# A change to a kernel

A Trainium2 kernel in raw Bass. Each change is traced through the code before it is run; then its result is given, and at the end why.

## The kernel

This version passes the check below. Parts that the changes do not touch are left out, as marked.

~~~python
from contextlib import ExitStack
import numpy as np
import concourse.bass as bass
from concourse import mybir
F32 = mybir.dt.float32
BF16 = mybir.dt.bfloat16
I32 = mybir.dt.int32
ALU = mybir.AluOpType
ACT = mybir.ActivationFunctionType
AX = mybir.AxisListType
P = 128
S, D = 4096, 256
T = S // P
DC = D // P
H, DH = 16, D // 16
VW = 32
EPS = 1e-5
G = 512
# ... lines 19 to 24 left out
FH, FD = 8, 64
INNER = FH * FD
HID = int(D * 4 * 2 / 3)
FC = [(c, min(P, HID - c)) for c in range(0, HID, P)]
DEPTH = 2
WINDOW = 128
QK_SCALE = 8.0
MASKED = -1.0e37
RSQRT_OPS = 13
ROOT_OPS = 11
# ... lines 35 to 52 left out
def rsqrt_guess(pool, out, var, sem, base):
    pool.tensor_scalar(out.bitcast(I32), var.bitcast(I32), -0.5, float(0x5F3759DF),
                       ALU.mult, ALU.add).then_inc(sem, 1)
def rsqrt_rounds(pool, out, var, tmp, sem, base, rounds):
    for k in rounds:
        at = base + 1 + 4 * k
        pool.wait_ge(sem, at)
        pool.tensor_tensor(tmp, out, var, ALU.mult).then_inc(sem, 1)
        pool.wait_ge(sem, at + 1)
        pool.tensor_tensor(tmp, tmp, out, ALU.mult).then_inc(sem, 1)
        pool.wait_ge(sem, at + 2)
        pool.tensor_scalar(tmp, tmp, -0.5, 1.5, ALU.mult, ALU.add).then_inc(sem, 1)
        pool.wait_ge(sem, at + 3)
        pool.tensor_tensor(out, out, tmp, ALU.mult).then_inc(sem, 1)
def newton(dve, out, half, tmp, sem, base):
    dve.wait_ge(sem, base)
    dve.tensor_scalar(out.bitcast(I32), half.bitcast(I32), -0.5, float(0x5F3759DF - (1 << 22) - (1 << 30)),
                      ALU.mult, ALU.add).then_inc(sem, 1)
    for k in range(3):
        at = base + 1 + 3 * k
        dve.wait_ge(sem, at)
        dve.tensor_tensor(tmp, out, half, ALU.mult).then_inc(sem, 1)
        dve.wait_ge(sem, at + 1)
        dve.tensor_tensor(tmp, tmp, out, ALU.mult).then_inc(sem, 1)
        dve.wait_ge(sem, at + 2)
        dve.scalar_tensor_tensor(out=out, in0=tmp, scalar=1.5, in1=out, op0=ALU.add, op1=ALU.mult).then_inc(sem, 1)
# ... lines 79 to 110 left out
HPC = P // DH
PARTS_STORED = 16 * NB
def project_tensors(nc, ctx):
    def sb(name, shape, dt=F32):
        return ctx.enter_context(nc.sbuf_tensor(name, shape, dt))
# ... lines 116 to 122 left out
         "mv": sb("ln_mean_var", [P, T, 2]), "rstd": sb("ln_rstd", [P, T]), "tmp": sb("ln_tmp", [P, T]),
# ... lines 124 to 126 left out
         "parts": [sb(f"part{i}", [P, 2, G], BF16) for i in range(3)],
# ... lines 128 to 130 left out
         "ps": [ctx.enter_context(nc.psum_tensor(f"p1_ps{i}", [P, G], F32)) for i in range(8)]}
# ... lines 132 to 170 left out
def pool_project(pool, t, s, keep):
    sel, y, den, dsq, vaug, parts, r1 = (t[k] for k in ("sel", "y", "den", "dsq", "vaug", "parts", "r1"))
# ... lines 173 to 217 left out
def dve_project(dve, t, s, xload):
    x, stats, mv, den, y, dsq, dd = (t[k] for k in ("x", "stats", "mv", "den", "y", "dsq", "dd"))
    scale, brow, ps, dot_ps = t["scale"], t["brow"], t["ps"], t["dot_ps"]
# ... lines 221 to 294 left out
def act_project(act, t, s):
    x, xT, dsq, y, ps, dot_ps, parts = (t[k] for k in ("x", "xT", "dsq", "y", "ps", "dot_ps", "parts"))
# ... lines 297 to 315 left out
    def squares(k):
# ... lines 317 to 333 left out
        act.activation(t["dd"][:, b, :], ps[2][:, :], ACT.Identity,
                       bias=t["wcol"][:, i * DC + c:i * DC + c + 1]).then_inc(s["dist_base"], 1)
# ... lines 336 to 360 left out
def pe_project(pe, const, t, s):
    x, xT, w, wsq, ps, dot_ps = (t[k] for k in ("x", "xT", "w", "wsq", "ps", "dot_ps"))
# ... lines 363 to 370 left out
    for kc in range(DC):
        mm = pe.matmul(ps[3][:, 0:D], ones[:, :], wsq["v"][:, kc, :], start=(kc == 0), stop=(kc == DC - 1))
# ... lines 373 to 383 left out
    for i in range(T):
# ... lines 385 to 388 left out
        for kc in range(DC):
            mm = pe.matmul(ps[b][:, 0:D], xT[:, kc, i * P:(i + 1) * P], w["v"][:, kc, :],
                           start=(kc == 0), stop=(kc == DC - 1))
        mm.then_inc(s["v_dot"], 1)
    def dots(k):
# ... lines 394 to 400 left out
        for kc in range(DC):
            mm = pe.matmul(dot_ps[k % 4][:, :], w[n][:, kc, c * P:(c + 1) * P], xT[:, kc, g * G:(g + 1) * G],
                           start=(kc == 0), stop=(kc == DC - 1))
        mm.then_inc(s["dot"], 1)
    def x_sums(k):
        g, i, n, c = BLOCKS[k]
        if i == 0 and c == 0:
# ... lines 408 to 412 left out
            for kc in range(DC):
                mm = pe.matmul(ps[2][:, :], ones[:, :], t["xsq_T"][:, kc, :], start=(kc == 0), stop=(kc == DC - 1))
            mm.then_inc(s["x_sums"], 1)
    def norms(k):
# ... lines 417 to 422 left out
        for j in range(4):
            col = (i * 4 + j) * H + c * HPC
            mm = pe.matmul(ps[7][:, col:col + HPC], t["ysq"][:, k % 2, j * P:(j + 1) * P], t["sel"][:, :],
# ... lines 426 to 447 left out
NT = T
# ... lines 449 to 470 left out
def attend_tensors(nc, ctx):
    def sb(name, shape, dt=F32):
        return ctx.enter_context(nc.sbuf_tensor(name, shape, dt))
    def bank(name):
        return ctx.enter_context(nc.psum_tensor(name + "_ps", [P, G], F32))
    return {"kst": [sb(f"k_stack{i}", [P, S], BF16) for i in range(2)],
            "qst": [sb(f"q_stack{i}", [P, P], BF16) for i in range(4)],
            "va": [sb(f"head_values{i}", [P, T, VW]) for i in range(2)],
            "p2": [sb(f"pair{i}", [P, Q2]) for i in range(3)],
            "p4": [sb(f"quad{i}", [P, Q4]) for i in range(3)],
            "p8": [sb(f"oct{i}", [P, Q8]) for i in range(2)],
# ... lines 482 to 488 stand in the diff
            "raw": [sb(f"head_raw{i}", [P, T, DH + 1]) for i in range(2)],
            "rsum": sb("row_sum_inv", [P, T]), "ho": sb("head_out", [P, T, DH]),
            "rot": [bank(f"rotating{i}") for i in range(NROT)],
            "ops": bank("out"), "inv": [bank(f"inverse{i}") for i in range(2)]}
ATTEND_SEMS = """k_loaded0 k_loaded1 q_loaded0 q_loaded1 q_loaded2 q_loaded3 heads_stored consts_set
    filled weighed emptied out_taken
    oct_inv quad_inv pair_inv top top_high top_parts sums_inv normalised denoms last_denoms pairs quads octs"""
# ... lines 496 to 498 left out
def sp_attend(sp, dram, t, s, ffn):
    def load_head(h):
        b = h % 2
        if h >= 2:
            sp.wait_ge(s["filled"], SLOT["S", 8 * NT * (h - 1) - 1] + 1)
            sp.wait_ge(s["weighed"], 8 * NT * (h - 1))
# ... lines 505 to 529 left out
def pe_attend(pe, const, t, s, ffn):
    qst, kst, va, w, pt, oT, ops = (t[k] for k in ("qst", "kst", "va", "w", "pt", "oT", "ops"))
    def bank(use):
        q = SLOT[use]
        if q >= NROT:
            pe.wait_ge(s["emptied"], q - NROT + 1)
        return t["rot"][q % NROT]
    def scores(n, j):
# ... lines 538 to 541 left out
        out = bank(("S", m))
        pe.matmul(out[:, :], qst[n % 4][:, :], kst[h % 2][:, j * G:(j + 1) * G],
                  start=True, stop=True).then_inc(s["filled"], 1)
    def row_of_tops(n):
        out = bank(("M", n))
# ... lines 547 to 553 stand in the diff
            c = 4 * g + j
            pe.matmul(out[:, j * P:(j + 1) * P], w[n % NW][:, c * P:(c + 1) * P], const["ident"][:, :],
                      start=(j == 0), stop=False, is_transpose=True, skip_group_check=True)
        if g == 0:
            pe.wait_ge(s["emptied"], SLOT["M", n] + 1)
        pe.matmul(out[:, :].rearrange("p (j q) -> p j q", j=4), t["minus"][:, :],
                  t["mrow"][n % 2][:, :].unsqueeze(1).broadcast_to([P, 4, P]),
                  start=False, stop=True, skip_group_check=True).then_inc(s["filled"], 1)
    def weigh(n, g):
        m = 8 * n + g
        pe.wait_ge(s["emptied"], SLOT["T", m] + 1)
        if g == 0 and n:
            pe.wait_ge(s["out_taken"], n)
        for j in range(4):
            keys = (4 * g + j) ^ (Q2 // P)
            mm = pe.matmul(ops[j * VW:(j + 1) * VW, 0:P], va[(n // NT) % 2][:, keys, :],
                           pt[m % NPT][:, j * P:(j + 1) * P], start=(g == 0), stop=(g == 7), skip_group_check=True)
        mm.then_inc(s["weighed"], 1)
# ... lines 572 to 593 left out
def act_attend(act, keep, t, s, ffn):
    w, pt, ops, oT = (t[k] for k in ("w", "pt", "ops", "oT"))
    def bank(use):
        act.wait_ge(s["filled"], SLOT[use] + 1)
        return t["rot"][SLOT[use] % NROT]
    def square(n, j):
        h, tile = divmod(n, NT)
        act.activation(w[n % NW][:, j * G:(j + 1) * G], bank(("S", 8 * n + j))[:, :], ACT.Square,
                       scale=keep["unit"][:, tile, h:h + 1]).then_inc(s["emptied"], 1)
    def denominators(m):
        n, j = divmod(m, 8)
        d = w[n % NW][:, j * G:(j + 1) * G]
# ... lines 606 to 612 stand in the diff
            act.wait_ge(s["weighed"], m - NPT + 1)
        act.activation(pt[m % NPT][:, :], bank(("T", m))[:, :], ACT.Exp).then_inc(s["emptied"], 1)
    def take_out(n):
        act.wait_ge(s["weighed"], 8 * n + 8)
        act.activation(oT[n % 2][:, :], ops[:, 0:P], ACT.Copy).then_inc(s["out_taken"], 1)
    def keep_out(n):
# ... lines 619 to 621 left out
        act.activation(t["raw"][h % 2][:, tile, :], bank(("F", n))[:, 0:DH + 1], ACT.Copy).then_inc(s["emptied"], 1)
    act.wait_ge(s["consts_set"], 4 + P // VW)
# ... lines 624 to 643 left out
def dve_attend(dve, t, s, ffn):
    p2, p4, p8, inv, top = t["p2"], t["p4"], t["p8"], t["inv"], t["top"]
# ... lines 646 to 658 left out
    def invert_pairs(k, c):
        dve.wait_ge(s["quad_inv"], 2 * k + 2)
        if 2 * k + c:
            dve.wait_ge(s["top"], 2 * k + c)
        other = p2[k % 3][:, (1 - c) * Q4:(2 - c) * Q4]
        dve.tensor_tensor(inv[k % 2][:, :], inv[(k + 1) % 2][:, :], other, ALU.mult).then_inc(s["pair_inv"], 1)
    def weights(k, c):
        n, u = divmod(k, 2)
        at = 2 * u + c
        d = half_row(t, k).rearrange("p (a n) -> p a n", a=2)[:, :, c * Q4:(c + 1) * Q4]
        dve.wait_ge(s["pair_inv"], 2 * k + c + 1)
        if at:
            dve.wait_ge(s["top"], 2 * k + c)
        dve.tensor_tensor_reduce(d, d, inv[k % 2][:, :].unsqueeze(1).broadcast_to([P, 2, Q4]), 0.5 * POLE * SHRINK,
                                 top[:, n % 4, at - 1:at] if at else LAST, ALU.mult, ALU.max,
                                 top[:, n % 4, at:at + 1]).then_inc(s["top"], 1)
# ... lines 675 to 680 stand in the diff
        dve.wait_ge(s["top_high"], n + 1)
        dve.tensor_scalar(mp[:, 1:2], mp[:, 0:1], -1.0, high, ALU.mult, ALU.add).then_inc(s["top_parts"], 1)
    def normalise(h):
        raw, rsum, ho = t["raw"][h % 2], t["rsum"], t["ho"]
        dve.wait_ge(s["emptied"], SLOT["F", (h + 1) * NT - 1] + 1)
# ... lines 686 to 716 left out
def pool_attend(pool, const, t, s, ffn):
    p2, p4, p8, fold = t["p2"], t["p4"], t["p8"], t["fold"]
    def products(k):
        d, pair, quad = half_row(t, k), p2[k % 3], p4[k % 3]
        pool.wait_ge(s["emptied"], SLOT["S", 4 * k + 2] + 1)
        pool.tensor_scalar(d[:, 0:HALF - G], d[:, 0:HALF - G], -1.5 * SHRINK, POLE * SHRINK, ALU.mult,
                           ALU.add).then_inc(s["denoms"], 1)
# ... lines 724 to 727 left out
        pool.tensor_tensor(pair[:, :], d[:, 0:Q2], d[:, Q2:HALF], ALU.mult).then_inc(s["pairs"], 1)
        pool.wait_ge(s["pairs"], k + 1)
        pool.tensor_tensor(quad[:, :], pair[:, 0:Q4], pair[:, Q4:Q2], ALU.mult).then_inc(s["quads"], 1)
        pool.wait_ge(s["quads"], k + 1)
        if k >= 2:
# ... lines 733 to 740 stand in the diff
    pool.tensor_copy(t["ident16"][:, :], const["ident"][:, :]).then_inc(s["consts_set"], 1)
    pool.memset(fold[:, :], 0.0).then_inc(s["consts_set"], 1)
    for j in range(P // VW):
        pool.wait_ge(s["consts_set"], j + 4)
        pool.affine_select(out=fold[:, :], in_=fold[:, :], compare_op=ALU.not_equal, fill=1.0, base=-j * VW,
                           pattern=[[-1, VW]], channel_multiplier=1).then_inc(s["consts_set"], 1)
# ... lines 747 to 755 left out
        pass
NWIN = DEPTH * T
SLOTS = 64
NFC = len(FC)
PER = G // P
# ... lines 761 to 775 stand in the diff
    f = {"wqkv": sb("wqkv", [P, DC, 3 * INNER]), "wo": sb("wo", [P, INNER // P, D]),
         "w1": sb("w1", [P, DC, 2 * HID]), "w2": sb("w2", [P, NFC, D]), "b1": sb("b1", [P, 2, NFC]),
         "lgb": sb("ln_gb", [P, 2, DC]), "qks": sb("qk_scales", [P, 4, FD]),
         "mask": sb("mask", [P, 2, 2 * WINDOW], BF16), "ident16": sb("ident_bf16", [P, P], BF16),
         "down1": sb("shift_rows", [P, P]), "corner": sb("shift_corner", [P, P]),
         "x": [sb(f"x{i}", [P, D]) for i in range(2)],
         "rope0": [sb(f"rope_in{i}", [P, 4, FD]) for i in range(2)], "rope": sb("rope", [P, 4, FD]),
         "xT": [sb(f"xT{i}", [P, DC, P + 1]) for i in range(2)], "shared": sb("shared", [P, 4, G]),
         "v": [sb(f"v{i}", [P, INNER]) for i in range(2)],
         "ssq": sb("ssq", [P, 2 * FH]), "rinv": sb("rinv", [P, 2 * FH]), "rtmp": sb("rtmp", [P, 2 * FH]), "lt": sb("ln_tmp", [P, 1]),
         "qT": sb("qT", [P, FH // 2, P]), "kT": sb("kT", [P, FH // 2, 2, P]),
# ... lines 787 to 806 stand in the diff
    return 4 * i - 2 * (i > 0) - 2 * (i > T)
def group_blocks(w, b):
    blocks = [(h, u) for h in range(FH) for u in ((0, 1) if w else (b,))]
    return [blocks[q:q + 4] for q in range(0, len(blocks), 4)]
def keys(w, b):
    return slice(0, 2 * WINDOW) if w else slice(b * WINDOW, (b + 1) * WINDOW)
def periods():
    for i in range(NWIN + 1):
        for slot in range(SLOTS):
            yield slot, i if i < NWIN else None, i - 1 if i else None
def sp_ffn(sp, dram, f, s):
    x_in, x_out = [dram["xn"], dram["x_mid"]], [dram["x_mid"], dram["x_ffn"]]
    def load_qkv(l):
        for c in range(DC):
            sp.dma_start(f["wqkv"][:, c, :], dram["wqkv"][l, c * P:(c + 1) * P, :]).then_inc(s["w_qkv"], 16)
        for i, name in ((0, "q_scale"), (2, "k_scale")):
            row = dram[name][l]
            sp.dma_start(f["qks"][:, i, :], row.partition_broadcast(P)).then_inc(s["w_qkv"], 16)
            sp.dma_start(f["qks"][:, i + 1, 0:FD // 2],
                         row[FD // 2:FD].partition_broadcast(P)).then_inc(s["w_qkv"], 16)
# ... lines 827 to 835 left out
        for part in range(2):
# ... lines 837 to 842 left out
        for part in range(2):
# ... lines 844 to 860 left out
    for slot, i, j in periods():
# ... lines 862 to 878 left out
def pe_ffn(pe, const, f, s):
    ident, ps = const["ident"], f["ps"]
    x, xT, wqkv, qk, qT, kT, sc, w1, hT = (f[k] for k in ("x", "xT", "wqkv", "qk", "qT", "kT", "s", "w1", "hT"))
# ... lines 882 to 888 left out
    def project(i, part):
        for c in range(DC):
            src = xT[i % 2][:, 0, 1:P + 1] if c == 0 else xT[i % 2][:, 1, 0:P]
            mm = pe.matmul(ps[0][:, :], src, wqkv[:, c, part * INNER:(part + 1) * INNER],
                           start=(c == 0), stop=(c == DC - 1))
        return mm
    def k_dot(i):
        l, w = window(i)
        pe.wait_ge(s["xT"], i + 1)
        pe.wait_ge(s["seam"], i + 1)
        if w == 0:
            pe.wait_ge(s["w_qkv"], QKV_LOADS * (l + 1))
        project(i, 1).then_inc(s["k_dot"], 1)
    def q_dot(i):
        pe.wait_ge(s["qk_squared"], 2 * i + 1)
        project(i, 0).then_inc(s["q_dot"], 1)
    def v_dot(i):
        pe.wait_ge(s["qk_squared"], 2 * i + 2)
        project(i, 2).then_inc(s["v_dot"], 1)
    def turn(part):
        for c in range(FH // 2):
            tr = pe.transpose(ps[0][:, c * P:(c + 1) * P], qk[:, part, c * P:(c + 1) * P], ident[:, :])
# ... lines 911 to 923 stand in the diff
        cols = keys(w, b)
        if hp == 0:
            pe.wait_ge(s["qk_T"], 2 * i + 2)
            if i:
                pe.wait_ge(s["x2"], i)
        else:
            pe.wait_ge(s["exps"], FH * i + 4)
        for out in ps:
            pe.matmul(out[:, :].rearrange("p (c n) -> p c n", c=2)[:, :, cols], f["ident16"][:, :],
                      f["mask"][:, b, cols].unsqueeze(1).broadcast_to([P, 2, cols.stop - cols.start]),
                      start=True, stop=False, skip_group_check=True)
        for c in range(2):
            for e, out in enumerate(ps):
                r = slice(e * FD, (e + 1) * FD)
                k = kT[r, hp + c, :, :].rearrange("p u n -> p (u n)")[:, cols]
                mm = pe.matmul(out[:, c * 2 * WINDOW + cols.start:c * 2 * WINDOW + cols.stop], qT[r, hp + c, :], k,
                               start=False, stop=True, skip_group_check=True)
        mm.then_inc(s["sims"], 1)
# ... lines 942 to 947 left out
                pe.wait_ge(s["s_T"], score_groups(i) + q - 1)
# ... lines 949 to 951 left out
    def weigh(i, h0):
        w, b = window(i)[1], i % 2
        place = {hu: (q, z) for q, group in enumerate(group_blocks(w, b)) for z, hu in enumerate(group)}
        if h0 == 0:
            pe.wait_ge(s["s_T"], score_groups(i + 1))
        for h in range(h0, h0 + FH // 2):
            us = (0, 1) if w else (b,)
            for u in us:
                q, z = place[h, u]
                mm = pe.matmul(ps[0][:, h * FD:(h + 1) * FD], f["sT"][q][:, z * P:(z + 1) * P],
                               f["v"][u][:, h * FD:(h + 1) * FD], start=(u == us[0]), stop=(u == us[-1]))
        if h0:
            mm.then_inc(s["weighed"], 1)
    def o_turn(i):
        pe.wait_ge(s["o_scaled"], i + 1)
        for c in range(INNER // P):
            tr = pe.transpose(ps[1][:, c * P:(c + 1) * P], f["o"][:, c * P:(c + 1) * P], ident[:, :])
        tr.then_inc(s["o_turned"], 1)
    def out_proj(i):
        l, w = window(i)
        pe.wait_ge(s["o_T"], i + 1)
        if w == 0:
            pe.wait_ge(s["w_wo"], 16 * (l + 1))
# ... lines 975 to 986 stand in the diff
        for c in range(DC):
            tr = pe.transpose(ps[1][:, c * P:(c + 1) * P], f["hn"][:, c * P:(c + 1) * P], ident[:, :])
        tr.then_inc(s["h_turned"], 1)
    def up(out, at, part, q):
        c0, mc = FC[q]
        for c in range(DC):
            mm = pe.matmul(out[0:mc, at * P:(at + 1) * P], w1[:, c, part * HID + c0:part * HID + c0 + mc],
                           hT[:, c, :], start=(c == 0), stop=(c == DC - 1))
        return mm
    def gates(j, half):
        l, w = window(j)
        if half == 0:
            pe.wait_ge(s["h_T"], j + 1)
# ... lines 1000 to 1026 stand in the diff
    pe.wait_ge(s["consts_set"], CONSTS_SET)
    for slot, i, j in periods():
        if i is not None:
            if slot == PE_X_TURN:
                x_turn(i)
            if slot == PE_K_DOT:
                k_dot(i)
            if slot == PE_Q_DOT:
                q_dot(i)
# ... lines 1036 to 1039 left out
            if slot == PE_K_TURN:
                k_turn(i)
            if slot in PE_SIMS:
                sims(i, 2 * PE_SIMS.index(slot))
            if slot in PE_S_TURN and (slot == PE_S_TURN[0] or i % T):
                s_turn(i, 2 * PE_S_TURN.index(slot))
            if slot in PE_PV:
                weigh(i, FH // 2 * PE_PV.index(slot))
            if slot == PE_O_TURN:
# ... lines 1049 to 1065 stand in the diff
def act_ffn(act, f, s):
    ps, qk, tmp, xT, kT, lgb = (f[k] for k in ("ps", "qk", "tmp", "xT", "kT", "lgb"))
    def copy_xT(i):
        act.wait_ge(s["x_turned"], i + 1)
        if i:
            act.wait_ge(s["v_dot"], i)
            act.wait_ge(s["seam"], i)
        act.activation(xT[i % 2][:, :, 1:P + 1], ps[0][:, 0:DC * P].rearrange("p (c n) -> p c n", c=DC),
                       ACT.Copy).then_inc(s["xT"], 1)
    def copy_and_square(i, part):
        if part and i:
            act.wait_ge(s["proj"], i)
        act.wait_ge(s[("q_dot", "k_dot")[part]], i + 1)
        act.activation(qk[:, part, :], ps[0][:, :], ACT.Copy)
        act.activation(tmp[:, part, :], ps[0][:, :], ACT.Square).then_inc(s["qk_squared"], 1)
    def copy_v(i):
        act.wait_ge(s["v_dot"], i + 1)
        if i:
            act.wait_ge(s["weighed"], i)
        act.activation(f["v"][i % 2][:, :], ps[0][:, :], ACT.Copy).then_inc(s["v_copied"], 1)
# ... lines 1086 to 1091 left out
    def exponentials(i, hp, e):
# ... lines 1093 to 1096 left out
            act.wait_ge(s["s_turned"], score_groups(i))
        for c in range(2):
            h = 2 * (hp + c) + e
            act.activation(f["s"][:, h, cols], ps[e][:, c * 2 * WINDOW + cols.start:c * 2 * WINDOW + cols.stop],
                           ACT.Exp, bias=f["ntop"][:, h:h + 1], scale=f["rinv"][:, h:h + 1],
                           accum_out=f["rs"][:, h:h + 1]).then_inc(s["exps"], 1)
    def copy_sT(i, q0):
        for q in (q0, q0 + 1):
            act.wait_ge(s["s_turned"], score_groups(i) + q + 1)
            act.activation(f["sT"][q][:, :], ps[q % 2][:, :], ACT.Copy).then_inc(s["s_T"], 1)
    def copy_oT(i):
        act.wait_ge(s["o_turned"], i + 1)
        act.activation(f["oT"][:, :, :], ps[1][:, :].rearrange("p (c n) -> p c n", n=P), ACT.Copy).then_inc(s["o_T"], 1)
    def norm(j):
        act.wait_ge(s["ln_mean"], j + 1)
        if j:
            act.wait_ge(s["h_turned"], j)
        act.activation(f["hn"][:, 0:P], f["x1"][j % 2][:, 0:P], ACT.Identity, bias=f["lm"][:, :], scale=f["lr"][:, :])
        act.activation(f["hn"][:, P:D], ps[1][:, 0:P], ACT.Identity, bias=f["lm"][:, :],
                       scale=f["lr"][:, :]).then_inc(s["normed"], 1)
# ... lines 1117 to 1136 stand in the diff
            if slot == ACT_XT:
                copy_xT(i)
            if slot == ACT_K:
                copy_and_square(i, 1)
            if slot == ACT_Q:
                copy_and_square(i, 0)
            if slot == ACT_V:
# ... lines 1144 to 1148 left out
            for half, slots in enumerate(ACT_EXPS):
                if slot in slots:
                    exponentials(i, 2 * half, slots.index(slot))
            if slot in ACT_ST and (slot == ACT_ST[0] or i % T):
                copy_sT(i, 2 * ACT_ST.index(slot))
            if slot == ACT_OT:
                copy_oT(i)
        if j is not None:
            if slot == ACT_NORM:
# ... lines 1158 to 1163 stand in the diff
def dve_ffn(dve, f, s):
    ps, tmp = f["ps"], f["tmp"]
    def squares(i):
        dve.wait_ge(s["qk_squared"], 2 * i + 2)
        if i:
# ... lines 1169 to 1176 stand in the diff
        if hp == 0:
            dve.wait_ge(s["rinv"], RSQRT_OPS * (i + 1))
        if i and hp == 0:
            dve.wait_ge(s["exps"], FH * i)
        for e in range(2):
            dve.tensor_reduce(f["top"][:, 2 * hp + e:2 * hp + e + 3:2],
                              ps[e][:, :].rearrange("p (c n) -> p c n", c=2)[:, :, cols],
                              AX.X, ALU.max).then_inc(s["tops"], 1)
        hs4 = slice(2 * hp, 2 * hp + 4)
        dve.wait_ge(s["tops"], 4 * i + hp + 2)
        dve.scalar_tensor_tensor(out=f["ntop"][:, hs4], in0=f["top"][:, hs4], scalar=-1.0,
                                 in1=f["rinv"][:, hs4], op0=ALU.mult, op1=ALU.mult).then_inc(s["neg_top"], 1)
    def invert_sums(i):
        dve.wait_ge(s["exps"], FH * (i + 1))
        dve.reciprocal(f["rsi"][:, :], f["rs"][:, :]).then_inc(s["rs_inv"], 1)
    def scale_out(i):
        dve.wait_ge(s["weighed"], i + 1)
        dve.wait_ge(s["rs_inv"], i + 1)
        dve.tensor_tensor(f["o"][:, :].rearrange("p (h d) -> p h d", d=FD),
                          ps[0][:, :].rearrange("p (h d) -> p h d", d=FD),
                          f["rsi"][:, :].unsqueeze(2).broadcast_to([P, FH, FD]), ALU.mult).then_inc(s["o_scaled"], 1)
    def first_sum(i):
        dve.wait_ge(s["proj"], i + 1)
        dve.wait_ge(s[f"x_in{i % 2}"], 32 * (i // 2 + 1))
        if i:
            dve.wait_ge(s["shifted"], i)
            dve.wait_ge(s["x2"], i - 1)
            dve.wait_ge(s["normed"], i - 1)
        dve.tensor_tensor(f["x1"][i % 2][:, :], ps[0][:, 0:D], f["x"][i % 2][:, :], ALU.add).then_inc(s["x1"], 1)
# ... lines 1206 to 1235 stand in the diff
            dve.wait_ge(s[f"stored{j % 2}"], 16 * (j // 2))
        dve.tensor_tensor(f["x2"][j % 2][:, :], ps[1][:, 0:D], f["x1"][j % 2][:, :], ALU.add).then_inc(s["x2"], 1)
    for slot, i, j in periods():
        if i is not None:
            if slot == DVE_SSQ:
                squares(i)
            if slot in DVE_TOPS:
                tops(i, 2 * DVE_TOPS.index(slot))
            if slot == DVE_SUMS:
                invert_sums(i)
            if slot == DVE_SCALE:
                scale_out(i)
            if slot == DVE_X1:
                first_sum(i)
# ... lines 1250 to 1259 stand in the diff
def pool_ffn(pool, const, f, s):
    qk, tmp, rope, xT, rinv = (f[k] for k in ("qk", "tmp", "rope", "xT", "rinv"))
    hf = FD // 2
    q3, k3 = (qk[:, j, :].rearrange("p (h d) -> p h d", d=FD) for j in range(2))
    tq, tk = (tmp[:, j, :].rearrange("p (h d) -> p h d", d=FD) for j in range(2))
    cosq, sinq, cosk, sink = (rope[:, j, :].unsqueeze(1).broadcast_to([P, FH, FD]) for j in range(4))
    drawn = f["s"][:, 0, :]
    def set_constants():
# ... lines 1268 to 1274 stand in the diff
        pool.wait_ge(s["consts_set"], 2)
        pool.affine_select(out=drawn, in_=drawn, compare_op=ALU.is_ge, fill=MASKED, base=WINDOW,
                           pattern=[[-1, 2 * WINDOW]], channel_multiplier=1).then_inc(s["consts_set"], 1)
        pool.affine_select(out=f["down1"][:, :], in_=f["down1"][:, :], compare_op=ALU.not_equal, fill=1.0, base=1,
                           pattern=[[-1, P]], channel_multiplier=1).then_inc(s["consts_set"], 1)
        pool.affine_select(out=f["corner"][:, :], in_=f["corner"][:, :], compare_op=ALU.not_equal, fill=1.0,
                           base=1 - P, pattern=[[-1, P]], channel_multiplier=1).then_inc(s["consts_set"], 1)
        pool.wait_ge(s["consts_set"], 5)
        pool.tensor_copy(f["mask"][:, 1, :], drawn).then_inc(s["consts_set"], 1)
        pool.tensor_copy(f["mask"][:, 0, 0:WINDOW], drawn[:, WINDOW:2 * WINDOW])
        pool.tensor_copy(f["mask"][:, 0, WINDOW:2 * WINDOW], drawn[:, 0:WINDOW]).then_inc(s["consts_set"], 1)
        pool.tensor_copy(f["ident16"][:, :], const["ident"][:, :]).then_inc(s["consts_set"], 1)
    def seam(i):
        b = i % 2
        if i:
            pool.wait_ge(s["v_dot"], i)
        if i % T == 0:
            pool.memset(xT[b][:, 1, 0:1], 0.0).then_inc(s["seam"], 1)
        else:
            pool.wait_ge(s["xT"], i)
            pool.tensor_copy(xT[b][:, 1, 0:1], xT[1 - b][:, 1, P:P + 1]).then_inc(s["seam"], 1)
    def scale_rope(i):
        l, w = window(i)
        if w == 0:
# ... lines 1299 to 1341 stand in the diff
        if i is not None:
            if slot == POOL_SEAM:
                seam(i)
            if slot == POOL_ROPE:
                scale_rope(i)
            if slot in POOL_NORMS:
                norms(i, POOL_NORMS.index(slot))
            if slot in POOL_Q:
# ... lines 1350 to 1355 stand in the diff
FINISH_SEMS = "weights turned hT proj with_bias with_x total"
def finish_tensors(nc, ctx):
    def sb(name, shape, dt=F32):
        return ctx.enter_context(nc.sbuf_tensor("o_" + name, shape, dt))
    return {"wo": sb("wo", [P, DC, D]), "bo": sb("bo", [P, D]),
            "xa": [sb(f"x{i}", [P, 3, PAIR, D]) for i in range(NBUF)],
            "hT": [sb(f"hT{i}", [P, DC * P]) for i in range(2)],
            "pt": [ctx.enter_context(nc.psum_tensor(f"o_t{i}", [P, G], F32)) for i in range(2)],
            "po": [ctx.enter_context(nc.psum_tensor(f"o_o{i}", [P, G], F32)) for i in range(2)]}
def sp_finish(sp, dram, o, s, loaded, stored):
    def rows(name, g):
        return dram[name].rearrange("(t p) d -> p t d", p=P)[:, g * PAIR:(g + 1) * PAIR, :]
    def load(g):
# ... lines 1369 to 1371 left out
        for i, n in enumerate(("heads", "x", "x_ffn")):
            sp.dma_start(o["xa"][b][:, i, :, :], rows(n, g)).then_inc(loaded[b], 16)
# ... lines 1374 to 1384 left out
def pe_finish(pe, const, o, s, loaded):
# ... lines 1386 to 1396 left out
    for t in range(T):
# ... lines 1398 to 1402 left out
        for c in range(DC):
            mm = pe.matmul(o["po"][t % 2][:, 0:D], o["hT"][t % 2][:, c * P:(c + 1) * P], o["wo"][:, c, :],
# ... lines 1405 to 1438 left out
def build(nc, dram):
    pe, act, dve, pool, sp = nc.tensor, nc.scalar, nc.vector, nc.gpsimd, nc.sync
    engines = (pe, act, dve, pool, sp)
    with ExitStack() as ctx:
        ident = ctx.enter_context(nc.sbuf_tensor("ident", [P, P], F32))
        ones = ctx.enter_context(nc.sbuf_tensor("ones", [P, P], F32))
# ... lines 1445 to 1447 left out
        ps = semaphores(nc, ctx, "p_", PROJECT_SEMS)
# ... lines 1449 to 1463 left out
            dve_project(dve, t, ps, xload)
            act_project(act, t, ps)
            pe_project(pe, const, t, ps)
            for eng in engines:
                after_project(eng, ps)
# ... lines 1469 to 1474 stand in the diff
            act_attend(act, keep, t, a, act_ffn(act, f, fs))
            pe_attend(pe, const, t, a, pe_ffn(pe, const, f, fs))
            for eng in engines:
                before_finish(eng, a, fs)
        with ExitStack() as phase:
# ... lines 1480 to 1495 left out
def kernel(**inputs):
# ... lines 1497 to 1504 left out
    for name, a in arrays.items():
        dram[name[3:]] = nc.dram_tensor(name, a.shape, F32, kind="ExternalInput").ap()
    for name, (shape, dt) in _SCRATCH.items():
        dram[name] = nc.dram_tensor("scratch_" + name, shape, dt, kind="Internal").ap()
    dram["out"] = nc.dram_tensor("out", (S, D), F32, kind="ExternalOutput").ap()
# ... lines 1510 to 1512 left out
~~~

## The check

Each version is built for the chip and then run in the instruction-level simulator with its race detector on. The run must end, and the outputs must be finite and agree with the reference within bounds. A version can fail by a data race, a semaphore race, a deadlock, NaN or inf, wrong values, a read of memory that it has not written, or a refusal by the build. The simulator fills memory that was never written with NaN and refuses most reads of bytes that still belong to an earlier tile.

## Change 1, to the kernel above

~~~diff
--- before.py
+++ after.py
@@ -482,7 +482,7 @@
             "w": [sb(f"weights{i}", [P, S]) for i in range(NW)],
             "pt": [sb(f"weights_T{i}", [P, G]) for i in range(NPT)],
             "top": sb("row_top", [P, 4, 4]),
-            "mp": [sb(f"top_parts{i}", [P, 2], BF16) for i in range(2)],
+            "mp": [sb(f"top_parts{i}", [P, P], BF16) for i in range(2)],
             "mrow": [sb(f"top_row{i}", [P, P], BF16) for i in range(2)],
             "minus": sb("minus_ones", [P, P], BF16), "pole": sb("pole", [P, 1]), "ident16": sb("identity_bf16", [P, P], BF16),
             "oT": [sb(f"out_T{i}", [P, P]) for i in range(2)], "fold": sb("fold", [P, VW]),
@@ -547,7 +547,7 @@
         if n == 0:
             pe.wait_ge(s["consts_set"], 4 + P // VW)
         pe.wait_ge(s["top_parts"], n + 1)
-        pe.matmul(out[0:2, 0:P], t["mp"][n % 2][:, :], t["ident16"][:, :], start=True, stop=True).then_inc(s["filled"], 1)
+        pe.matmul(out[:, 0:P], t["mp"][n % 2][:, :], t["ident16"][:, :], start=True, stop=True).then_inc(s["filled"], 1)
     def turn(n, g):
         out = bank(("T", 8 * n + g))
         for j in range(4):
@@ -606,7 +606,7 @@
         act.wait_ge(s["emptied"], SLOT["S", m] + 1)
         act.activation(d, d, ACT.Identity, bias=t["pole"][:, :], scale=-1.5 * SHRINK).then_inc(s["last_denoms"], 1)
     def copy_row(n):
-        act.activation(t["mrow"][n % 2][0:2, :], bank(("M", n))[0:2, 0:P], ACT.Copy).then_inc(s["emptied"], 1)
+        act.activation(t["mrow"][n % 2][:, :], bank(("M", n))[:, 0:P], ACT.Copy).then_inc(s["emptied"], 1)
     def exponentials(n, g):
         m = 8 * n + g
         if m >= NPT:
@@ -675,6 +675,8 @@
     def split_top(n):
         mp, high = t["mp"][n % 2], top[:, n % 4, 3:4]
         dve.wait_ge(s["top"], 4 * n + 4)
+        if n == 0:
+            dve.wait_ge(s["consts_set"], 1)
         if n >= 2:
             dve.wait_ge(s["filled"], SLOT["M", n - 2] + 1)
         dve.tensor_copy(mp[:, 0:1], high).then_inc(s["top_high"], 1)
@@ -733,8 +735,8 @@
             pool.wait_ge(s["oct_inv"], k - 1)
         pool.tensor_tensor(p8[k % 2][:, :], quad[:, 0:Q8], quad[:, Q8:Q4], ALU.mult).then_inc(s["octs"], 1)
     pool.memset(t["pole"][:, :], POLE * SHRINK)
-    for row in t["mrow"]:
-        pool.memset(row[:, :], 0.0)
+    for parts in t["mp"]:
+        pool.memset(parts[:, :], 0.0)
     pool.memset(t["minus"][:, :], 0.0).then_inc(s["consts_set"], 1)
     pool.wait_ge(s["consts_set"], 1)
     pool.memset(t["minus"][0:2, :], -1.0).then_inc(s["consts_set"], 1)
@@ -761,15 +763,17 @@
 FULL = HID // P
 REST = HID - FULL * P
 QKV_LOADS, MLP_LOADS = 16 * (DC + 6), 16 * (DC + 2 * DC + 3 + 2 * NFC)
-PE_X_TURN, PE_K_DOT, PE_Q_DOT, PE_V_DOT, PE_Q_TURN, PE_K_TURN = 0, 4, 6, 8, 20, 24
-PE_SIMS, PE_S_TURN, PE_PV, PE_O_TURN, PE_WO, PE_SHIFT = (28, 36), (42, 46), (50, 52), 56, 58, 62
-PE_H_TURN, PE_GATES, PE_EARLY, PE_LATE, PE_DOWN = 5, (8, 10), (12, 13), (16, 18), (21, 22)
-ACT_XT, ACT_K, ACT_Q, ACT_V, ACT_QT, ACT_KT = 1, 5, 7, 9, 21, 25
-ACT_EXPS, ACT_ST, ACT_OT, ACT_NORM, ACT_HT, ACT_GELU = ((32, 33), (40, 41)), (43, 47), 57, 3, 6, 14
-DVE_SSQ, DVE_TOPS, DVE_SUMS, DVE_SCALE, DVE_X1 = 12, (32, 40), 45, 56, 62
-DVE_STATS, DVE_GATE_EARLY, DVE_GATE_LATE, DVE_X2 = 2, 20, 21, 26
-POOL_SEAM, POOL_ROPE, POOL_NORMS, POOL_Q, POOL_K = 0, 4, (13, 14), (15, 16, 17), (18, 19, 20, 21)
-SP_LOAD, SP_QKV, SP_WO, SP_MLP, SP_STORE = 0, 14, 60, 26, 28
+PE_X_TURN, PE_K_DOT, PE_Q_DOT, PE_V_DOT, PE_Q_TURN, PE_K_TURN = 0, 4, 8, 16, 21, 25
+PE_SIMS, PE_S_TURN, PE_PV, PE_O_TURN, PE_WO = (28, 36), (44, 48), (52, 54), 58, 60
+PE_SHIFT, PE_H_TURN, PE_GATES, PE_LAST_GATES, PE_UP, PE_LAST_UP, PE_DOWN = 1, 9, (11, 12), 14, 16, 20, (22, 24)
+ACT_XT, ACT_K, ACT_Q, ACT_V, ACT_QT, ACT_KT = 1, 5, 9, 18, 22, 26
+ACT_EXPS, ACT_ST, ACT_OT = ((32, 33), (40, 41)), (45, 49), 59
+ACT_NORM, ACT_HT, ACT_GATES, ACT_LAST_GATES, ACT_GELU = 7, 10, 13, 15, 16
+DVE_SSQ, DVE_TOPS, DVE_SUMS, DVE_SCALE, DVE_X1 = 13, (32, 40), 45, 58, 63
+DVE_STATS, DVE_GATE, DVE_LAST_GATE, DVE_X2 = 4, 20, 24, 27
+POOL_SEAM, POOL_ROPE, POOL_NORMS, POOL_Q, POOL_K = 0, 2, (14, 15), (16, 17, 18), (19, 20, 21, 22)
+POOL_FACTORS = 5
+SP_LOAD, SP_QKV, SP_WO, SP_MLP, SP_STORE = 0, 18, 62, 28, 30
 def ffn_tensors(nc, ctx):
     def sb(name, shape, dt=F32):
         return ctx.enter_context(nc.sbuf_tensor("f_" + name, shape, dt))
@@ -787,20 +791,22 @@
          "s": sb("sim", [P, FH, 2 * WINDOW]),
          "x1": [sb(f"x1_{i}", [P, D]) for i in range(2)],
          "st": sb("ln_stats", [P, 2, 6]), "mv": sb("ln_mv", [P, 2]), "lr": sb("ln_rstd", [P, 1]),
-         "lm": sb("ln_mean", [P, 1]), "hn": sb("hn", [P, D]), "hT": sb("hT", [P, DC, P]),
-         "hh": sb("hidden", [P, NFC, P]), "x2": [sb(f"x2_{i}", [P, D]) for i in range(2)],
+         "lm": sb("ln_mean", [P, 1]), "hn": sb("hn", [P, D]), "last": sb("hidden_last", [P, P]), "x2": [sb(f"x2_{i}", [P, D]) for i in range(2)],
          "ps": [ctx.enter_context(nc.psum_tensor(f"second_ps{i}", [P, G], F32)) for i in range(2)]}
-    f.update({n: sb(n, [P, FH]) for n in ("top", "ntop", "rs", "rsi")})
+    f.update({n: sb(n, [P, FH]) for n in ("ntop", "rs", "rsi")})
     sh = f["shared"]
     f["qk"], f["tmp"], f["sT"] = sh[:, 0:2, :], sh[:, 2:4, :], [sh[:, i, :] for i in range(4)]
+    f["hT"], f["full"] = f["s"][:, 0, :].rearrange("p (c n) -> p c n", n=P), f["s"][:, 1:4, :].rearrange("p a n -> p (a n)")
+    f["hh"] = [f["full"][:, q * P:(q + 1) * P] for q in range(FULL)] + [f["last"][:, :]]
     f["o"], f["oT"] = sh[:, 0, :], sh[:, 1, :].rearrange("p (c n) -> p c n", n=P)
     return f
 FFN_SEMS = """w_qkv w_wo w_mlp x_in0 x_in1 stored0 stored1
-    x_turned q_dot k_dot v_dot qk_turned sims s_turned weighed o_turned proj shifted h_turned gates late down
-    xT qk_squared v_copied qk_T exps s_T o_T normed h_T gelu
-    sq_sums ssq rinv tops neg_top rs_inv o_scaled x1 ln_stats ln_agg ln_rstd ln_mean gated x2
-    consts_set seam roped q_swapped q_straight q_rot k_scaled k_swapped k_straight k_rot"""
+    x_turned q_dot k_dot v_dot qk_turned sims s_turned weighed o_turned proj shifted h_turned gates last_gates up last_up down
+    xT qk_squared v_copied qk_T exps s_T o_T normed h_T gates_kept gelu
+    sq_sums ssq rinv tops neg_top rs_inv o_scaled x1 ln_stats ln_agg ln_var ln_rstd ln_mean gated x2
+    consts_set seam roped q_rot k_rot"""
 CONSTS_SET = 8
+Q_STEPS, K_STEPS = 3, 4
 def window(i):
     return divmod(i, T)
 def score_groups(i):
@@ -911,13 +917,11 @@
         tr.then_inc(s["qk_turned"], 1)
     def q_turn(i):
         pe.wait_ge(s["v_copied"], i + 1)
-        if i:
-            pe.wait_ge(s["gated"], NFC * (i - 1) + NFC - PER)
-        pe.wait_ge(s["q_rot"], i + 1)
+        pe.wait_ge(s["q_rot"], Q_STEPS * (i + 1))
         turn(0)
     def k_turn(i):
         pe.wait_ge(s["qk_T"], 2 * i + 1)
-        pe.wait_ge(s["k_rot"], i + 1)
+        pe.wait_ge(s["k_rot"], K_STEPS * (i + 1))
         turn(1)
     def sims(i, hp):
         w, b = window(i)[1], i % 2
@@ -975,12 +979,12 @@
         for c in range(INNER // P):
             mm = pe.matmul(ps[0][:, 0:D], f["oT"][:, c, :], f["wo"][:, c, :], start=(c == 0), stop=(c == INNER // P - 1))
         mm.then_inc(s["proj"], 1)
-    def shift(i):
-        w = window(i)[1]
-        pe.wait_ge(s["x1"], i + 1)
-        mm = pe.matmul(ps[1][:, 0:P], f["down1"][:, :], f["x1"][i % 2][:, P:D], start=True, stop=(w == 0))
+    def shift(j):
+        w = window(j)[1]
+        pe.wait_ge(s["x1"], j + 1)
+        mm = pe.matmul(ps[1][:, 0:P], f["down1"][:, :], f["x1"][j % 2][:, P:D], start=True, stop=(w == 0))
         if w:
-            mm = pe.matmul(ps[1][:, 0:P], f["corner"][:, :], f["x1"][(i + 1) % 2][:, P:D], start=False, stop=True)
+            mm = pe.matmul(ps[1][:, 0:P], f["corner"][:, :], f["x1"][(j + 1) % 2][:, P:D], start=False, stop=True)
         mm.then_inc(s["shifted"], 1)
     def h_turn(j):
         pe.wait_ge(s["normed"], j + 1)
@@ -1000,27 +1004,30 @@
             if w == 0:
                 pe.wait_ge(s["w_mlp"], MLP_LOADS * (l + 1))
         for q in (2 * half, 2 * half + 1):
-            up(ps[1], q, 1, q)
-    def early(j, part):
-        if part and j + 1 < NWIN:
-            pe.wait_ge(s["v_copied"], j + 2)
+            mm = up(ps[1], q, 1, q)
+        if half:
+            mm.then_inc(s["gates"], 1)
+    def last_gates(j):
+        pe.wait_ge(s["gates_kept"], NFC * j + PER)
         for q in range(PER, NFC):
-            mm = up(ps[0], q - PER + 2 * (1 - part), part, q)
-        if part == 0:
-            mm.then_inc(s["gates"], 1)
-    def late(j, half):
-        if half == 0:
-            pe.wait_ge(s["gelu"], NFC * j + PER)
-        for q in (2 * half, 2 * half + 1):
+            mm = up(ps[1], q - PER, 1, q)
+        mm.then_inc(s["last_gates"], 1)
+    def all_up(j):
+        pe.wait_ge(s["gates_kept"], NFC * (j + 1))
+        for q in range(PER):
             mm = up(ps[1], q, 0, q)
+        mm.then_inc(s["up"], 1)
+    def last_up(j):
+        pe.wait_ge(s["gated"], NFC * j + PER)
+        for q in range(PER, NFC):
+            mm = up(ps[1], q - PER + 2, 0, q)
+        mm.then_inc(s["last_up"], 1)
+    def down(j, half):
         if half:
-            mm.then_inc(s["late"], 1)
-    def down(j, half):
-        if half == 0:
             pe.wait_ge(s["gated"], NFC * (j + 1))
         for c in range(half * NFC // 2, (half + 1) * NFC // 2):
             rows = FC[c][1] + (c == NFC - 1)
-            mm = pe.matmul(ps[1][:, 0:D], f["hh"][0:rows, c, :], f["w2"][0:rows, c, :],
+            mm = pe.matmul(ps[1][:, 0:D], f["hh"][c][0:rows, :], f["w2"][0:rows, c, :],
                            start=(c == 0), stop=(c == NFC - 1))
         if half:
             mm.then_inc(s["down"], 1)
@@ -1049,17 +1056,19 @@
                 o_turn(i)
             if slot == PE_WO:
                 out_proj(i)
+        if j is not None:
             if slot == PE_SHIFT:
-                shift(i)
-        if j is not None:
+                shift(j)
             if slot == PE_H_TURN:
                 h_turn(j)
             if slot in PE_GATES:
                 gates(j, PE_GATES.index(slot))
-            if slot in PE_EARLY:
-                early(j, 1 - PE_EARLY.index(slot))
-            if slot in PE_LATE:
-                late(j, PE_LATE.index(slot))
+            if slot == PE_LAST_GATES:
+                last_gates(j)
+            if slot == PE_UP:
+                all_up(j)
+            if slot == PE_LAST_UP:
+                last_up(j)
             if slot in PE_DOWN:
                 down(j, PE_DOWN.index(slot))
         yield
@@ -1117,20 +1126,29 @@
     def copy_hT(j):
         l, w = window(j)
         act.wait_ge(s["h_turned"], j + 1)
+        act.wait_ge(s["s_turned"], score_groups(j + 1))
         if j:
-            act.wait_ge(s["late"], j)
+            act.wait_ge(s["last_up"], j)
         if w == 0:
             act.wait_ge(s["w_mlp"], MLP_LOADS * (l + 1))
         act.activation(f["hT"][:, 0, :], ps[1][:, 0:P], ACT.Identity, bias=lgb[:, 1, 0:1], scale=lgb[:, 0, 0:1])
         act.activation(f["hT"][:, 1, :], ps[1][:, P:2 * P], ACT.Identity, bias=lgb[:, 1, 1:2],
                        scale=lgb[:, 0, 1:2]).then_inc(s["h_T"], 1)
+    def keep_gates(j, q0, q1):
+        if q0 == 0:
+            act.wait_ge(s["gates"], j + 1)
+            if j:
+                act.wait_ge(s["down"], j)
+        else:
+            act.wait_ge(s["last_gates"], j + 1)
+        for q in range(q0, q1):
+            mc = FC[q][1]
+            act.activation(f["hh"][q][0:mc, :], ps[1][0:mc, (q - q0) * P:(q - q0 + 1) * P], ACT.Identity,
+                           bias=f["b1"][0:mc, 1, q:q + 1]).then_inc(s["gates_kept"], 1)
     def gelu(j):
-        act.wait_ge(s["gates"], j + 1)
-        if j:
-            act.wait_ge(s["down"], j)
-        for q, (c0, mc) in enumerate(FC):
-            src = ps[1][0:mc, q * P:(q + 1) * P] if q < PER else ps[0][0:mc, (q - PER) * P:(q - PER + 1) * P]
-            act.activation(f["hh"][0:mc, q, :], src, ACT.Gelu, bias=f["b1"][0:mc, 1, q:q + 1]).then_inc(s["gelu"], 1)
+        act.wait_ge(s["gates_kept"], NFC * (j + 1))
+        act.activation(f["full"][:, 0:FULL * P], f["full"][:, 0:FULL * P], ACT.Gelu).then_inc(s["gelu"], 1)
+        act.activation(f["last"][0:REST, :], f["last"][0:REST, :], ACT.Gelu).then_inc(s["gelu"], 1)
     act.wait_ge(s["consts_set"], CONSTS_SET)
     for slot, i, j in periods():
         if i is not None:
@@ -1158,6 +1176,10 @@
                 norm(j)
             if slot == ACT_HT:
                 copy_hT(j)
+            if slot == ACT_GATES:
+                keep_gates(j, 0, PER)
+            if slot == ACT_LAST_GATES:
+                keep_gates(j, PER, NFC)
             if slot == ACT_GELU:
                 gelu(j)
         yield
@@ -1169,8 +1191,6 @@
             dve.wait_ge(s["rinv"], RSQRT_OPS * i)
         dve.tensor_reduce(f["ssq"][:, :], tmp[:, :, :].rearrange("p j (h d) -> p (j h) d", d=FD),
                           AX.X, ALU.add).then_inc(s["sq_sums"], 1)
-        dve.wait_ge(s["sq_sums"], 2 * i + 1)
-        dve.tensor_scalar(f["ssq"][:, :], f["ssq"][:, :], 1e-24, None, ALU.max).then_inc(s["sq_sums"], 1)
     def tops(i, hp):
         cols = keys(window(i)[1], i % 2)
         dve.wait_ge(s["sims"], 2 * i + hp // 2 + 1)
@@ -1206,30 +1226,28 @@
     def stats(j):
         dve.wait_ge(s["shifted"], j + 1)
         if j:
-            dve.wait_ge(s["normed"], j)
+            dve.wait_ge(s["ln_mean"], j)
         dve.bn_stats(f["st"][:, 0, :], f["x1"][j % 2][:, 0:P])
         dve.bn_stats(f["st"][:, 1, :], ps[1][:, 0:P]).then_inc(s["ln_stats"], 1)
         dve.wait_ge(s["ln_stats"], j + 1)
         dve.bn_aggr(f["mv"][:, :], f["st"][:, :, :]).then_inc(s["ln_agg"], 1)
         dve.wait_ge(s["ln_agg"], j + 1)
-        dve.tensor_scalar(f["mv"][:, 1:2], f["mv"][:, 1:2], EPS, -0.5, ALU.add, ALU.mult).then_inc(s["ln_rstd"], 1)
-        newton(dve, f["lr"][:, :], f["mv"][:, 1:2], f["lt"][:, :], s["ln_rstd"], ROOT_OPS * j + 1)
-        dve.wait_ge(s["ln_rstd"], ROOT_OPS * (j + 1))
-        dve.scalar_tensor_tensor(out=f["lm"][:, :], in0=f["mv"][:, 0:1], scalar=-1.0, in1=f["lr"][:, :],
-                                 op0=ALU.mult, op1=ALU.mult).then_inc(s["ln_mean"], 1)
+        dve.tensor_scalar(f["mv"][:, 1:2], f["mv"][:, 1:2], EPS, None, ALU.add).then_inc(s["ln_var"], 1)
     def gate(bank, at, q):
         c0, mc = FC[q]
-        dve.scalar_tensor_tensor(out=f["hh"][0:mc, q, :], in0=bank[0:mc, at * P:(at + 1) * P],
-                                 scalar=f["b1"][0:mc, 0, q:q + 1], in1=f["hh"][0:mc, q, :],
+        dve.scalar_tensor_tensor(out=f["hh"][q][0:mc, :], in0=bank[0:mc, at * P:(at + 1) * P],
+                                 scalar=f["b1"][0:mc, 0, q:q + 1], in1=f["hh"][q][0:mc, :],
                                  op0=ALU.add, op1=ALU.mult).then_inc(s["gated"], 1)
-    def gate_early(j):
-        dve.wait_ge(s["gelu"], NFC * (j + 1))
-        for q in range(PER, NFC):
-            gate(ps[0], q - PER + 2, q)
-    def gate_late(j):
-        dve.wait_ge(s["late"], j + 1)
+    def gate_first(j):
+        dve.wait_ge(s["gelu"], 2 * j + 1)
+        dve.wait_ge(s["up"], j + 1)
         for q in range(PER):
             gate(ps[1], q, q)
+    def gate_last(j):
+        dve.wait_ge(s["gelu"], 2 * j + 2)
+        dve.wait_ge(s["last_up"], j + 1)
+        for q in range(PER, NFC):
+            gate(ps[1], q - PER + 2, q)
     def second_sum(j):
         dve.wait_ge(s["down"], j + 1)
         if j >= 2:
@@ -1250,10 +1268,10 @@
         if j is not None:
             if slot == DVE_STATS:
                 stats(j)
-            if slot == DVE_GATE_EARLY:
-                gate_early(j)
-            if slot == DVE_GATE_LATE:
-                gate_late(j)
+            if slot == DVE_GATE:
+                gate_first(j)
+            if slot == DVE_LAST_GATE:
+                gate_last(j)
             if slot == DVE_X2:
                 second_sum(j)
         yield
@@ -1268,7 +1286,7 @@
         pool.memset(drawn, 0.0)
         pool.memset(f["down1"][:, :], 0.0)
         pool.memset(f["corner"][:, :], 0.0)
-        pool.memset(f["hh"][0:FD, NFC - 1, :], 1.0).then_inc(s["consts_set"], 1)
+        pool.memset(f["last"][0:FD, :], 1.0).then_inc(s["consts_set"], 1)
         pool.wait_ge(s["consts_set"], 1)
         pool.affine_select(out=drawn, in_=drawn, compare_op=ALU.is_ge, fill=MASKED, base=0,
                            pattern=[[1, 2 * WINDOW]], channel_multiplier=-1).then_inc(s["consts_set"], 1)
@@ -1299,43 +1317,54 @@
             pool.wait_ge(s["w_qkv"], QKV_LOADS * (l + 1))
         pool.wait_ge(s[f"x_in{i % 2}"], 32 * (i // 2 + 1))
         if i:
-            pool.wait_ge(s["k_straight"], i)
+            pool.wait_ge(s["k_rot"], K_STEPS * i)
         pool.tensor_tensor(rope[:, :, :], f["rope0"][i % 2][:, :, :], f["qks"][:, :, :],
                            ALU.mult).then_inc(s["roped"], 1)
     def norms(i, step):
         if step == 0:
-            pool.wait_ge(s["sq_sums"], 2 * i + 2)
+            pool.wait_ge(s["sq_sums"], i + 1)
             if i:
                 pool.wait_ge(s["exps"], FH * i)
+            pool.tensor_scalar(f["ssq"][:, :], f["ssq"][:, :], 1e-24, None, ALU.max).then_inc(s["ssq"], 1)
+            pool.wait_ge(s["ssq"], i + 1)
             rsqrt_guess(pool, rinv[:, :], f["ssq"][:, :], s["rinv"], RSQRT_OPS * i)
         rsqrt_rounds(pool, rinv[:, :], f["ssq"][:, :], f["rtmp"][:, :], s["rinv"], RSQRT_OPS * i,
                      (range(1), range(1, 3))[step])
+    def norm_factors(j):
+        pool.wait_ge(s["ln_var"], j + 1)
+        if j:
+            pool.wait_ge(s["normed"], j)
+        rsqrt_guess(pool, f["lr"][:, :], f["mv"][:, 1:2], s["ln_rstd"], RSQRT_OPS * j)
+        rsqrt_rounds(pool, f["lr"][:, :], f["mv"][:, 1:2], f["lt"][:, :], s["ln_rstd"], RSQRT_OPS * j, range(3))
+        pool.wait_ge(s["ln_rstd"], RSQRT_OPS * (j + 1))
+        pool.tensor_scalar(f["lm"][:, :], f["mv"][:, 0:1], -1.0, f["lr"][:, :], ALU.mult,
+                           ALU.mult).then_inc(s["ln_mean"], 1)
     def rotate_q(i, step):
         if step == 0:
-            pool.wait_ge(s["sq_sums"], 2 * i + 2)
+            pool.wait_ge(s["sq_sums"], i + 1)
             pool.wait_ge(s["roped"], i + 1)
             pool.tensor_tensor(tq[:, :, 0:hf], q3[:, :, hf:FD], sinq[:, :, 0:hf], ALU.mult)
-            pool.tensor_tensor(tq[:, :, hf:FD], q3[:, :, 0:hf], sinq[:, :, hf:FD], ALU.mult).then_inc(s["q_swapped"], 1)
+            pool.tensor_tensor(tq[:, :, hf:FD], q3[:, :, 0:hf], sinq[:, :, hf:FD], ALU.mult).then_inc(s["q_rot"], 1)
         if step == 1:
-            pool.wait_ge(s["q_swapped"], i + 1)
-            pool.tensor_tensor(q3, q3, cosq, ALU.mult).then_inc(s["q_straight"], 1)
+            pool.wait_ge(s["q_rot"], Q_STEPS * i + 1)
+            pool.tensor_tensor(q3, q3, cosq, ALU.mult).then_inc(s["q_rot"], 1)
         if step == 2:
-            pool.wait_ge(s["q_straight"], i + 1)
+            pool.wait_ge(s["q_rot"], Q_STEPS * i + 2)
             pool.tensor_tensor(qk[:, 0, :], qk[:, 0, :], tmp[:, 0, :], ALU.add).then_inc(s["q_rot"], 1)
     def rotate_k(i, step):
         if step == 0:
             pool.wait_ge(s["rinv"], RSQRT_OPS * (i + 1))
             pool.tensor_tensor(k3, k3, rinv[:, FH:].unsqueeze(2).broadcast_to([P, FH, FD]),
-                               ALU.mult).then_inc(s["k_scaled"], 1)
+                               ALU.mult).then_inc(s["k_rot"], 1)
         if step == 1:
-            pool.wait_ge(s["k_scaled"], i + 1)
+            pool.wait_ge(s["k_rot"], K_STEPS * i + 1)
             pool.tensor_tensor(tk[:, :, 0:hf], k3[:, :, hf:FD], sink[:, :, 0:hf], ALU.mult)
-            pool.tensor_tensor(tk[:, :, hf:FD], k3[:, :, 0:hf], sink[:, :, hf:FD], ALU.mult).then_inc(s["k_swapped"], 1)
+            pool.tensor_tensor(tk[:, :, hf:FD], k3[:, :, 0:hf], sink[:, :, hf:FD], ALU.mult).then_inc(s["k_rot"], 1)
         if step == 2:
-            pool.wait_ge(s["k_swapped"], i + 1)
-            pool.tensor_tensor(k3, k3, cosk, ALU.mult).then_inc(s["k_straight"], 1)
+            pool.wait_ge(s["k_rot"], K_STEPS * i + 2)
+            pool.tensor_tensor(k3, k3, cosk, ALU.mult).then_inc(s["k_rot"], 1)
         if step == 3:
-            pool.wait_ge(s["k_straight"], i + 1)
+            pool.wait_ge(s["k_rot"], K_STEPS * i + 3)
             pool.tensor_tensor(qk[:, 1, :], qk[:, 1, :], tmp[:, 1, :], ALU.add).then_inc(s["k_rot"], 1)
     set_constants()
     for slot, i, j in periods():
@@ -1350,6 +1379,8 @@
                 rotate_q(i, POOL_Q.index(slot))
             if slot in POOL_K:
                 rotate_k(i, POOL_K.index(slot))
+        if j is not None and slot == POOL_FACTORS:
+            norm_factors(j)
         yield
 NBUF, PAIR = 6, 2
 AHEAD = NBUF - 2
@@ -1469,6 +1500,7 @@
         with ExitStack() as phase:
             f = ffn_tensors(nc, phase)
             t = attend_tensors(nc, phase)
+            f["top"] = t["ops"][:, P:P + FH]
             sp_attend(sp, dram, t, a, sp_ffn(sp, dram, f, fs))
             pool_attend(pool, const, t, a, pool_ffn(pool, const, f, fs))
             dve_attend(dve, t, a, dve_ffn(dve, f, fs))
~~~

### Trace

1. Diff in order.
 - `mp` grows from [P,2] to [P,P] BF16; `row_of_tops` and `copy_row` use all 128 rows; `split_top` waits `consts_set` 1; Pool clears `mp` instead of `mrow`.
 - Slot constants move; `hT` and `full` become views of `f["s"]`, with a new `last`; `top` leaves SBUF.
 - Semaphores `gates_kept`, `last_gates`, `up`, `last_up`, `ln_var` come in; `q_rot` and `k_rot` count 3 and 4 per window.
 - `shift` moves to the next period, slot 1. The MLP's gate and up products all use `ps[1]`. `down` half 0 loses its wait.
 - ACT gets `keep_gates` and a two-instruction `gelu`. The DVE norm root and the ssq maximum move to Pool.
 - `f["top"] = t["ops"][:, P:P + FH]` puts the score tops in attend's `out` bank.

2. `mp`. Are columns 2 to 127 defined before PE reads them? Pool clears both buffers before the `minus` memset that raises `consts_set` to 1. DVE waits for 1 before writing columns 0 and 1, and PE waits for `4 + P // VW` = 8 at n=0. Output rows 2 to 127 are zero and `copy_row` fills all of `mrow`, so the removed memset is not missed.

3. Space. HID = 682, FULL = 5, REST = 42, NFC = 6. Dropped: `hT` 1024 B, `hh` 3072 B, `top` 32 B. Added: `last` 512 B and `mp` 504 B. SBUF shrinks.

4. Views. `hT` is `s[:,0,:]`, 256 columns = 2*128. `full` is `s[:,1:4,:]`, 768 columns with 640 used. Can `copy_hT(j)` overwrite scores still being transposed? It waits `s_turned` at `score_groups(j + 1)`, all groups of window j. Can `exponentials(i)` overwrite hidden values? They follow `sims(i)`, which waits `x2` ≥ i; `x2` follows `down(i-1)`. Both directions close.

5. `last`. Pool sets rows 0:64 to 1.0. Gates, Gelu and the product touch rows 0:42, and `down` reads 43 rows, so row 42 remains 1.0. Closed.

6. Root on Pool, j=0: DVE raises `ln_var` to 1. Guess makes `ln_rstd` 1, three rounds of four make 13, and the wait is for 13. `lm` then raises `ln_mean` to 1. At j=1 `stats` waits `ln_mean` 1 before touching `mv`, and Pool waits `normed` 1 before `lr`. At the last window, j=63, the root starts at base 819 and ends at 832. Counts agree. The -1.0 immediate with the `lr` pointer is a scalar pair; all inputs are SBUF.

7. ssq: DVE raises `sq_sums` once per window, Pool waits i+1, raises `ssq`, then waits for it before the guess. DVE's next write waits `rinv` 13*i. `q_rot`: 1, 2, 3 and PE waits 3(i+1); `k_rot`: 1 to 4 and PE waits 4(i+1). At i=1 they go 4, 5, 6 and 5 to 8. Closed.

8. `shift` moved. `first_sum(i)` waits `shifted` ≥ i, so shifts through i-1 have read `x1[i % 2]`. `shift(j)` writes `ps[1]` after `out_proj(j)` waited `o_T`. Does `x_turn(i)`, now ahead of that shift, wait for `first_sum(i-1)` to read `ps[0]`? Its body is left out, so this carries no verdict.

9. Order of the MLP. PE 9 `h_turn`, 11/12 gates, 14 last gates, 16 up, 20 last up, 22/24 down. ACT 7 norm, 10 `hT`, 13/15 keeps, 16 Gelu. DVE 4 stats, 20 and 24 gates, 27 sum. For j=0 `gates_kept` reaches 4 before last gates write `ps[1]`, and 6 before `all_up`. `gelu` reaches 1 then 2, `gated` 4 then 6. `last_up` waits `gated` 4, DVE slot 20 waits `up` 1, and `q_turn` at 21 waits `v_copied` from ACT 18. No cycle appears in the ffn streams.

10. `down` half 0. After `last_up`, which wrote `ps[1]` columns 256:512, PE reaches slot 22 and writes `ps[1][:, 0:D]`, columns 0:256, reading `hh[0..2]`. Those blocks are final, since `gated` ≥ 6j+4 was awaited. Does anything hold these matmuls until DVE's `gate_last` has read columns 256:512? The wait `gated` ≥ 6(j+1) now sits under `if half:`. For j=0 DVE waits `last_up` 1, then reads blocks 4 and 5 from `ps[1]`, while PE may issue three matmuls into the same bank and all four quadrants. Bytes are disjoint, and `start=True` clears bits rather than data, so values survive by byte. The bank is shared without order. The Trainium skill's page "PSUM — Partial Sum Buffer" says a TensorE write and a VectorE read in one bank and quadrant collide even at disjoint columns. Only attend instructions interleaved between slots 20 and 22, and `q_turn` at 21, could separate them, and no wait does so.

11. `f["top"]`. DVE `tops` writes `ops` columns 128:136 on all partitions, then `scalar_tensor_tensor` reads them for `ntop`. The operands are legal: fp32, one PSUM input. Attend's `weigh(n, g)` writes `ops[j * VW:(j + 1) * VW, 0:P]`, four quadrants of the same bank, and ACT's `take_out` reads `ops[:, 0:P]`. Is there an order? `weigh` waits `emptied` and `out_taken`; `tops` waits `sims`, `rinv` and `exps`. None of the printed waits orders `tops` against every `weigh` and `take_out`. The streams share engine queues, but DVE's writes wait only for a particular ffn matmul, and PE goes on with later attend matmuls. For i=0, hp=0, after `sims` 1 DVE writes column 128 while PE may be accumulating any of the 8 key groups. Bytes stay disjoint (0:128 against 128:136), so this too is a bank conflict and not an overwrite.

12. Among the other users of `ps[1]`: `norm` follows `ln_mean`, after `bn_stats`; `h_turn`, which writes it, follows `normed`; `keep_gates` precedes both up products. Those are ordered.

13. Weighing. Semaphore counts, shapes, aliases and values hold by bytes. Two places share a PSUM bank across engines without a wait: `tops` against attend's `weigh` and `take_out`, and `gate_last` against `down` half 0. The first recurs in all 64 windows and is met first if banks are judged as units. The remaining doubt is whether the detector compares banks or only bytes. If only bytes, the version would pass, its riskiest access being `tops` into `ops`, saved by the disjoint columns. The forecast is a data race through a PSUM bank conflict.

Verdict before the run: it fails with a data race (chance of passing: 45 in 100).

### Result

The version failed with a data race.

~~~text
PsumBankConflict: PSUM bank conflict (core 0): DVE WRITE(out_ps) and the earlier Activation READ(out_ps) both use PSUM bank 5, partitions 0-31, and nothing orders them: the earlier instruction is Activation instruction #336 and engine DVE is only synchronized with Activation instructions through #333.
Prior Instruction I-45818 : ACT Activation wait:S[a_weighed]>=16 out=[dt.float32@out_T1_set:[[128, 128], [1, 128]]] in=[dt.float32@out_ps_set:[[512, 128], [1, 128]], 0, 1, 0] func=ActivationFunctionType.Copy  update:S[a_out_taken]++1
Current Instruction I-21220 : DVE TensorReduce wait:S[f_rinv]>=13 out=[dt.float32@out_ps_set+128:[[512, 128], [2, 2]]] in=[dt.float32@second_ps0_set:[[512, 128], [256, 2], [1, 128]]] op=AluOpType.max axis=AxisListType.X  update:S[f_tops]++1
~~~

## Trying a fix

Step 11 found this: bank 5 is `out_ps`. DVE's `tops` (I-21220, `f_rinv` >= 13) writes column 128 on while ACT's `take_out` (I-45818, instruction #336) reads columns 0:128; DVE is synchronized only through #333. `top` needs storage outside that bank; step 10's `down` needs its wait back.

~~~diff
--- before.py
+++ after.py
@@ -766,5 +766,5 @@
 PE_X_TURN, PE_K_DOT, PE_Q_DOT, PE_V_DOT, PE_Q_TURN, PE_K_TURN = 0, 4, 8, 16, 21, 25
 PE_SIMS, PE_S_TURN, PE_PV, PE_O_TURN, PE_WO = (28, 36), (44, 48), (52, 54), 58, 60
-PE_SHIFT, PE_H_TURN, PE_GATES, PE_LAST_GATES, PE_UP, PE_LAST_UP, PE_DOWN = 1, 9, (11, 12), 14, 16, 20, (22, 24)
+PE_SHIFT, PE_H_TURN, PE_GATES, PE_LAST_GATES, PE_UP, PE_LAST_UP, PE_DOWN = 1, 9, (11, 12), 14, 16, 20, (24, 25)
 ACT_XT, ACT_K, ACT_Q, ACT_V, ACT_QT, ACT_KT = 1, 5, 9, 18, 22, 26
 ACT_EXPS, ACT_ST, ACT_OT = ((32, 33), (40, 41)), (45, 49), 59
@@ -794,5 +794,5 @@
          "lm": sb("ln_mean", [P, 1]), "hn": sb("hn", [P, D]), "last": sb("hidden_last", [P, P]), "x2": [sb(f"x2_{i}", [P, D]) for i in range(2)],
          "ps": [ctx.enter_context(nc.psum_tensor(f"second_ps{i}", [P, G], F32)) for i in range(2)]}
-    f.update({n: sb(n, [P, FH]) for n in ("ntop", "rs", "rsi")})
+    f.update({n: sb(n, [P, FH]) for n in ("top", "ntop", "rs", "rsi")})
     sh = f["shared"]
     f["qk"], f["tmp"], f["sT"] = sh[:, 0:2, :], sh[:, 2:4, :], [sh[:, i, :] for i in range(4)]
@@ -1024,5 +1024,5 @@
         mm.then_inc(s["last_up"], 1)
     def down(j, half):
-        if half:
+        if half == 0:
             pe.wait_ge(s["gated"], NFC * (j + 1))
         for c in range(half * NFC // 2, (half + 1) * NFC // 2):
@@ -1501,5 +1501,4 @@
             f = ffn_tensors(nc, phase)
             t = attend_tensors(nc, phase)
-            f["top"] = t["ops"][:, P:P + FH]
             sp_attend(sp, dram, t, a, sp_ffn(sp, dram, f, fs))
             pool_attend(pool, const, t, a, pool_ffn(pool, const, f, fs))
~~~

With `top` in SBUF, the ffn stream no longer touches `out_ps`. The 32 bytes fit, since `hT` and `hh` freed 4096 and `last` and `mp` took 1016. The first `down` matmul now follows `gate_last`; its wait stays at slot 24, where PE already had it, and half 1 at 25 still precedes DVE slot 27. What remains is a hidden fault, chiefly whether the left-out `x_turn` waits for `x1`. A pass is the likelier outcome. Chance of passing: 78 in 100.

The patched version passed the check.

The pass confirms that nothing unordered shares `out_ps` once `top` is back in SBUF; the version was not run on a chip. That hunk cures the fault and gives up the move of `top` to PSUM. The `down` hunks were never tested alone, so their need is not proven by a run; they give up the overlap of three `down` matmuls with `gate_last`. No further printed place needs mending.

## Why change 1 failed

The deciding rule is on the Trainium skill's PSUM page: ScalarE and VectorE on one bank and quadrant at the same time raise `PSUM_COLLISION` even at disjoint columns, and colliding reads mostly return wrong data. A chip is exposed when the accesses overlap in time. Before the change `top` had its own SBUF tensor, so `tops` never wrote to the out bank.

The trace in hindsight. The forecast of a data race was right. Step 11 decided it: it named the out bank and both `weigh` and `take_out`, with no printed wait ordering `tops` against all of them. The result settles step 13's doubt: the detector compares banks and partitions, not only bytes. Step 10's pair, `down` half 0 against `gate_last` in `ps[1]`, is not in the message, and the patched version orders it, so no run shows whether the check would have refused it. Step 8 left `x_turn` open because its body is left out; the patched version passed with those lines as they were. Step 10's remark on interleaved attend instructions also touched left-out lines.

To carry over. When a small tensor moves from SBUF into spare columns of a PSUM bank, check each access to it against every other engine's accesses to that bank and quadrant, since accesses to disjoint columns must be ordered all the same, by a wait or by a chain of waits.
